# A change to a kernel

A Trainium2 kernel in raw Bass. Each change is traced through the code before it is run; then its result is given, and at the end why.

## The inputs

From the reference program:

~~~python
kernel_name = 'mk_xattn_ffn_d1_seqx_r2_7a6f9c'
~~~

The reference program's inputs, by name, type and shape:

~~~text
x: float32 [8, 1024, 512]
ctx_2048: float32 [8, 1601, 1024]
mask_BxS2_if0: int32 [8, 1601]
L0_xattn_W_in: float32 [512, 512]
L0_xattn_b_in: float32 [512]
L0_xattn_g_res: float32 [512]
L0_xattn_g_init: float32 [1024]
L0_ffn_Wq: float32 [512, 512]
L0_ffn_Wk: float32 [512, 512]
L0_ffn_Wv: float32 [512, 512]
L0_ffn_Wqa: float32 [512, 64]
L0_ffn_Wqb: float32 [64, 512]
L0_ffn_Wka: float32 [512, 64]
L0_ffn_Wkb: float32 [64, 512]
L0_ffn_Wg1a: float32 [512, 16]
L0_ffn_Wg1b: float32 [16, 512]
L0_ffn_bg1: float32 [512]
L0_ffn_Wg2a: float32 [512, 16]
L0_ffn_Wg2b: float32 [16, 512]
L0_ffn_bg2: float32 [512]
L0_ffn_We: float32 [512, 4]
L0_ffn_Wga: float32 [512, 64]
L0_ffn_Wgb: float32 [64, 512]
L0_ffn_norm_w: float32 [64]
L0_ffn_Wo: float32 [512, 512]
~~~

## The kernel

This version passes the check below. Parts that the changes do not touch are left out, as marked.

~~~python
import math
from contextlib import ExitStack
import concourse.bass as bass
from concourse import mybir
ALU = mybir.AluOpType
ACT = mybir.ActivationFunctionType
AX = mybir.AxisListType
F32 = mybir.dt.float32
BF16 = mybir.dt.bfloat16
I32 = mybir.dt.int32
F32R = mybir.dt.float32r
LOOP_FROM, UNROLL = 4, 2
P = 128
D = 512
KC = D // P
H, DK = 8, 64
PAIRS = H // 2
NE = 4
SLOTS = 1 + NE
LORA, GLR = 64, 16
LN_EPS = 1e-5
RMS_EPS = 1e-5
NORMALIZER = 16.0
SCALE = DK ** -0.5
LOGP = -0.001
B_COEF = math.exp(LOGP)
WEIGHTS = 2 + 3 * KC
SELECTED = 12
SMALL = 5 + 5 + 5 + 2
LN_A = math.log(-math.expm1(LOGP))
def xattn_ffn(nc, x, ctx_in, lens, w_in, b_in, g_res, g_init, wq, wk, wv, wqa, wqb, wka, wkb,
              wg1a, wg1b, bg1, wg2a, wg2b, bg2, we, wga, wgb, norm_w, wo, out):
    B, S, _ = x.shape
    PLEN, DG = ctx_in.shape[1], ctx_in.shape[2]
    TB = S // P
    NT = B * TB
    LC = -(-PLEN // P)
    LCF = PLEN // P
    TAIL = PLEN - LCF * P
    NCOL = B * LC
# ... lines 41 to 44 left out
    with stack:
        def sb(name, shape, dt=F32):
            return stack.enter_context(nc.sbuf_tensor(name, shape, dt))
        def sem(name):
            return stack.enter_context(nc.semaphore(name))
        bank = [stack.enter_context(nc.psum_tensor(f"bank{i}", [P, D], F32)) for i in range(8)]
# ... lines 51 to 62 left out
        keep = sb("keep", [P, NT + UNROLL])
        wq_hi, wk_hi, wv_hi, w_in_hi = (sb(n, [P, KC, D], F32R) for n in ("wq_hi", "wk_hi", "wv_hi", "w_in_hi"))
        wq_lo, wk_lo, wv_lo, w_in_lo = (sb(n, [P, KC, D], F32R) for n in ("wq_lo", "wk_lo", "wv_lo", "w_in_lo"))
        wo_s = sb("wo_s", [P, KC, D])
        low_hi, low_lo = (sb(n, [P, KC, 2 * P + NE], F32R) for n in ("low_hi", "low_lo"))
        we_s = sb("we_s", [P, KC, NE])
        w_up_hi, w_up_lo = (sb(n, [P, 2, D], F32R) for n in ("w_up_hi", "w_up_lo"))
        g_res_s = sb("g_res_s", [P, KC])
        b_in_s = sb("b_in_s", [P, D])
        g_init_s = sb("g_init_s", [P, D])
# ... lines 73 to 88 left out
        rs2 = sb("rs2", [P, 2])
        xhat_hi = sb("xhat_hi", [P, KC, P], F32R)
        xhat_lo = sb("xhat_lo", [P, KC, P], F32R)
        tri_bound = sb("tri_bound", [P, P], BF16)
        dist = sb("dist", [P, P])
        decay_w = sb("decay_w", [P, P])
        dist_p = decay_w
        carry_y = sb("carry_y", [P, P])
        in_past = sb("in_past", [P, P])
        w_depool, w_carry = decay_w, carry_y
        depool = sb("depool", [P, 2, D])
        resid = sb("resid", [P, D])
        x1 = sb("x1", [P, D])
        xn_hi = sb("xn_hi", [P, KC, P], F32R)
        xn_lo = sb("xn_lo", [P, KC, P], F32R)
# ... lines 104 to 121 left out
        q1 = sb("q1", [P, D])
        k1 = sb("k1", [P, D])
        q2 = sb("q2", [P, D])
        v = sb("v", [P, 2, D])
        v_e = sb("v_e", [P, NE, D])
        gate_l = sb("gate_l", [P, 3, D])
        g_norm = sb("g_norm", [P, D])
# ... lines 129 to 131 left out
        k2_exp = sb("k2_exp", [P, D])
        k2_sum = sb("k2_sum", [P, H])
        k2_rec = sb("k2_rec", [P, H])
        k2_fac = sb("k2_fac", [P, H])
        e1p = sb("e1p", [P, D])
        e1m = sb("e1m", [P, D])
        e2p = sb("e2p", [P, D])
        e2m = sb("e2m", [P, D])
        dec = sb("dec", [P, 2, 2, PAIRS, SLOTS])
        dec_first = sb("dec_first", [P, 2, PAIRS, SLOTS])
        kt1 = sb("kt1", [P, 2, D])
        kt2 = sb("kt2", [P, D])
        q1_t = sb("q1_t", [P, PAIRS, P])
        k1_t = sb("k1_t", [P, PAIRS, P])
        q2_t = sb("q2_t", [P, PAIRS, P])
        k2_t = sb("k2_t", [P, PAIRS, P])
        att1 = sb("att1", [P, 2, PAIRS, P])
        att2 = sb("att2", [P, 2, PAIRS, P])
        state = sb("state", [P, PAIRS, SLOTS, DK])
# ... lines 151 to 153 left out
        o_rs = sb("o_rs", [P, H])
        o_n = sb("o_n", [P, D])
        o_sq = o_n
        o_t = sb("o_t", [P, KC, P])
        ctx_bin = o_n[:, :].bitcast(BF16)
        ones, mean_of, mean_of_q = mask2[:, 0, :], mask2[:, 1, :], cum_mat2[:, :]
        lens_rows = in_past[:, :].bitcast(I32)
# ... lines 161 to 168 left out
        ends = scratch[1][:, 1, 0:NCOL].rearrange("p (b c) -> p b c", b=B)
        wrapped = scratch[1][:, 2, 0:NCOL]
        hi_no = scratch[1][:, 3, 0:NCOL]
        w_stage = [[g_norm, q2, q1, k1], [x1, e1p, e1m, e2p], [o, resid, q1_t[:, :, :].rearrange("p a t -> p (a t)"), k2_exp]]
        w_low = kt1[:, :, :].rearrange("p a n -> p (a n)").rearrange("p (c n) -> p c n", c=KC)
        w_in_rows = ctx[:, :, :].rearrange("p a n -> p (a n)").rearrange("p (c n) -> p c n", c=KC)
        lo_no = scratch[2][:, 0, 0:NCOL]
# ... lines 176 to 178 left out
        before = scratch[3][:, 0, 0:NT].rearrange("p (b t) -> p b t", b=B)
# ... lines 180 to 214 left out
        res_out = [sem(f"res_out{j}") for j in range(2)]
        def moved(eng, semaphores, tile, par):
            if not isinstance(tile, int) or tile >= 0:
                eng.wait_ge(semaphores[par], (tile - par) * 8 + 16)
        def at(eng, semaphore, tile):
            if isinstance(tile, int):
                if tile < 0:
                    return
                tile = min(tile, NT - 1)
            eng.wait_ge(semaphore, tile + 1)
        def summed(eng, tile, parts=2 * NE + 1):
            eng.wait_ge(s["o_sum"], (2 * NE + 1) * tile + parts)
        def heads(a):
            return a.rearrange("p (h d) -> p h d", h=H)
        def over_heads(col):
            return col.unsqueeze(2).to_broadcast([P, H, DK])
        def run(eng, step):
            for i in range(LOOP_FROM):
                step(i, i % UNROLL)
            with eng.Fori(LOOP_FROM, NT, UNROLL) as i:
                for u in range(UNROLL):
                    step(i + u, u)
            for i in range(NT, NT + 2):
                step(i, i % UNROLL)
        def live(tile):
            return not isinstance(tile, int) or 0 <= tile < NT
        block = stack.enter_context(nc.Block())
        @block.sync
        def _(sp):
            sp.wait_ge(s["consts_made"], 1)
            for b in range(B):
                sp.dma_start(lens_i[b * LCF:(b + 1) * LCF, :],
                             lens[b, 0:LCF * P].rearrange("(c k) -> c k", k=P)).then_inc(s["lens_in"], 16)
            sp.dma_start(lens_i[B * LCF:NCOL, 0:TAIL], lens[:, LCF * P:PLEN]).then_inc(s["lens_in"], 16)
            for dst, src in ((w_in_rows, w_in), (wo_s, wo)):
                sp.dma_start(dst[:, :, :], src.rearrange("(c p) n -> p c n", p=P)).then_inc(s["weights_in"], 16)
            for stage, src in zip(w_stage, (wq, wk, wv)):
                for k in range(KC):
                    sp.dma_start(stage[k][:, :], src[k * P:(k + 1) * P, :]).then_inc(s["weights_in"], 16)
            def load_x(t, par):
                at(sp, s["resid_made"], t - 2)
                sp.dma_start(xs[:, par, :], x_rows[bass.ds(t * P, P), :]).then_inc(x_in[par], 16)
            def load_ctx(t, par):
                at(sp, s["dep_made"], t - 2)
                at(sp, s["ctx_sq"], t - 2)
                row = sp.value_load(first_row[0:1, bass.ds(t, 1)], min_val=0, max_val=B * PLEN - P)
                sp.dma_start(ctx[:, par, :], ctx_rows[bass.ds(row, P), :]).then_inc(ctx_loaded[par], 16)
            load_x(0, 0)
            sp.wait_ge(s["tables_ready"], 1)
            sp.wait_ge(s["w_in_turned"], 1)
            load_ctx(0, 0)
            def step(i, u):
                if not isinstance(i, int) or i + 1 < NT:
                    load_ctx(i + 1, 1 - u)
                    load_x(i + 1, 1 - u)
                if live(i - 2):
                    at(sp, s["res_made"], i - 2)
                    sp.dma_start(out_rows[bass.ds((i - 2) * P, P), :], x1_late[:, u, :]).then_inc(res_out[u], 16)
            for i in range(LOOP_FROM):
                step(i, i % 2)
            with sp.Fori(LOOP_FROM, NT - 2, 2) as i:
                for u in range(2):
                    step(i + u, u)
            for i in range(NT - 2, NT + 2):
                step(i, i % 2)
            for par in range(2):
                moved(sp, res_out, NT - 2 + par, par)
        @block.gpsimd
        def _(pool):
# ... lines 284 to 296 left out
            g.memset(keep[:, :], 1.0)
            g.memset(w_low[:, :, :], 0.0)
            g.memset(state[:, :, :, :], 0.0)
            g.memset(depool[:, 1, :], 0.0)
            g.iota(row_no[:, :], pattern=[[0, 1]], base=1, channel_multiplier=1,
                   allow_small_or_imprecise_dtypes=True)
            g.iota(rank[:, :], pattern=[[-1, NE]], base=NE, channel_multiplier=0,
# ... lines 304 to 308 left out
            g.iota(row_start, pattern=[[PLEN, B], [0, TB]], base=0, channel_multiplier=0,
                   allow_small_or_imprecise_dtypes=True).then_inc(s["consts_made"], 1)
            pool.wait_ge(s["consts_made"], 1)
            done = 0
            def then(ins):
                nonlocal done
                done += 1
                ins.then_inc(s["consts_selected"], 1)
                pool.wait_ge(s["consts_selected"], done)
# ... lines 318 to 337 left out
            def step(i, u):
# ... lines 339 to 352 left out
                if live(a):
# ... lines 354 to 356 left out
                    moved(pool, res_out, b - 2, pb)
                    g.tensor_tensor(xs[:, pa, :], xs[:, pa, :], b_in_s[:, :], ALU.add).then_inc(s["xb_made"], 1)
                if live(c):
                    at(pool, s["sig_made"], c)
                    at(pool, s["g_normed"], c)
                    at(pool, s["o_gated_made"], c - 1)
                    g.tensor_tensor(g_silu[:, :], g_norm[:, :], sig, ALU.mult).then_inc(s["silu_made"], 1)
                if live(c):
                    for j, one, two in ((0, s["a1e_masked"], s["a2e_masked"]), (1, s["a1o_masked"], s["a2o_masked"])):
# ... lines 366 to 369 left out
                if live(b):
                    if not live(a):
                        at(pool, s["x1_made"], b)
                        moved(pool, res_out, b - 2, pb)
                    g.tensor_copy(x1_late[:, pb, :], x1[:, :]).then_inc(s["x1_moved"], 1)
                if live(c):
                    at(pool, s["o_sq_made"], c)
# ... lines 377 to 380 left out
                if live(b):
# ... lines 382 to 384 left out
                    at(pool, s["k1_turned"], b - 1)
                    g.tensor_tensor(kt1[:, pb, :], k1[:, :], e1m[:, :], ALU.mult).then_inc(s["kt1_made"], 1)
                    at(pool, s["gt2_exped"], b)
                    at(pool, s["k2_exped"], b)
                    at(pool, s["kt2_made"], b - 1)
                    g.tensor_tensor(e2m[:, :], k2_exp[:, :], e2m[:, :], ALU.mult).then_inc(s["k2d_made"], 1)
                if live(a):
                    at(pool, s["dep_copied"], a)
                    at(pool, s["x1_made"], a - 1)
                    g.tensor_tensor(resid[:, :], depool[:, pa, :], g_init_s[:, :], ALU.mult).then_inc(s["dep_scaled"], 1)
                    at(pool, s["dep_scaled"], a)
                    at(pool, s["xb_made"], a)
                    g.tensor_tensor(resid[:, :], resid[:, :], xs[:, pa, :], ALU.add).then_inc(s["resid_made"], 1)
                    at(pool, s["x1_var"], a)
                    g.tensor_tensor(rs2[:, pa:pa + 1], var2[:, :], minus_half[:, 0:1], ALU.pow).then_inc(s["x1_rs"], 1)
                if live(c):
                    at(pool, s["state_added"], c)
# ... lines 402 to 406 left out
        def _(act):
            sc = nc.scalar
            sc.preload_act_table_set("natural_log_exp_and_others")
            sc.dma_start(g_res_s[:, :], g_res.rearrange("(c p) -> p c", p=P),
                         allow_slow_non_contiguous=True).then_inc(s["small_in"], 16)
            sc.dma_start(b_in_s[:, :], b_in.unsqueeze(0).to_broadcast([P, D])).then_inc(s["small_in"], 16)
            sc.dma_start(g_init_s[:, :], g_init[0:D].unsqueeze(0).to_broadcast([P, D])).then_inc(s["small_in"], 16)
            sc.dma_start(norm_s[:, :], norm_w.unsqueeze(0).to_broadcast([P, DK])).then_inc(s["small_in"], 16)
            sc.dma_start(we_s[:, :, :], we.rearrange("(c p) n -> p c n", p=P)).then_inc(s["small_in"], 16)
            act.wait_ge(s["consts_made"], 1)
            for c0, w, src in ((0, LORA, wqa), (LORA, LORA, wka), (P, LORA, wga), (P + 64, GLR, wg1a),
                               (P + 96, GLR, wg2a)):
                sc.dma_start(w_low[:, :, c0:c0 + w], src.rearrange("(c p) n -> p c n", p=P)).then_inc(s["small_in"], 16)
            for r0, h, src in ((0, 0, wqb), (64, 0, wkb), (0, 1, wgb), (64, 1, wg1b), (96, 1, wg2b)):
                sc.dma_start(w_up_rows[r0:r0 + src.shape[0], h, :], src).then_inc(s["small_in"], 16)
            for r0, src in ((64 + GLR, bg1), (96 + GLR, bg2)):
                sc.dma_start(w_up_rows[r0:r0 + 1, 1, :], src.unsqueeze(0)).then_inc(s["small_in"], 16)
            act.wait_ge(s["small_in"], 16 * SMALL)
            sc.copy(w_up_hi[:, :, :], w_up_rows[:, :, :]).then_inc(s["weights_rounded"], 1)
            for n, (stage, hi) in enumerate(zip(w_stage, (wq_hi, wk_hi, wv_hi))):
                for k in range(KC):
                    act.wait_ge(s["centred"], n * KC + k + 1)
                    sc.copy(hi[:, k, :], stage[k][:, :]).then_inc(s["weights_rounded"], 1)
            act.wait_ge(s["centred"], 3 * KC + 1)
            sc.copy(low_hi[:, :, 0:2 * P], w_low)
            sc.copy(low_hi[:, :, 2 * P:2 * P + NE], we_s[:, :, :]).then_inc(s["weights_rounded"], 1)
            def step(i, u):
                a, b, c = i, i - 1, i - 2
                pa, pb, pc = u, 1 - u, u
                if live(a):
                    moved(act, ctx_loaded, a, pa)
                    at(act, s["ctx_var"], a - 1)
                    at(act, s["o_turned"], a - 3)
                    sc.activation(ctx_bin, ctx[:, pa, :], ACT.Square, accum_out=ctx_ss[:, :]).then_inc(s["ctx_sq"], 1)
                if live(b):
                    at(act, s["l_sub_made"], b)
# ... lines 443 to 452 left out
                if live(a):
                    at(act, s["xhat_turned"], a)
                    at(act, s["w_made"], a - 1)
                    sc.copy(xhat_hi[:, :, :], bank[0][:, :].rearrange("p (c t) -> p c t", c=KC)).then_inc(s["xhat_t_made"], 1)
                    at(act, s["dist_pos"], a)
                    at(act, s["dep_made"], a - 1)
                    sc.activation(decay_w[:, :], dist_p[:, :], ACT.Exp, scale=LN_A).then_inc(s["decay_made"], 1)
                    sc.activation(carry_y[96:P, :], dist[96:P, :], ACT.Exp, scale=LN_A,
                                  bias=carry_bias[96:P, :]).then_inc(s["carry_made"], 1)
                if live(b):
                    at(act, s["q1_made"], b)
                    at(act, s["qt1_made"], b - 1)
                    sc.mul(q1[:, :], bank[7][:, :], rs2[:, pb:pb + 1]).then_inc(s["q1_copied"], 1)
                    at(act, z_min[2], b)
                    sc.activation(gate_l[:, 2, :], gate_l[:, 2, :], ACT.Exp).then_inc(z_exp[2], 1)
                    at(act, z_exp[2], b)
# ... lines 469 to 471 left out
                    at(act, s["qt2_made"], b - 1)
                    sc.mul(q2[:, :], bank[4][:, :], fac_q[:, 0:1]).then_inc(s["q2_copied"], 1)
                    at(act, s["k1_made"], b)
                    at(act, s["kt1_made"], b - 1)
                    sc.mul(k1[:, :], bank[3][:, :], rs2[:, pb:pb + 1]).then_inc(s["k1_copied"], 1)
                    at(act, z_min[0], b)
                    sc.activation(gate_l[:, 0, :], gate_l[:, 0, :], ACT.Exp).then_inc(z_exp[0], 1)
                    at(act, z_exp[0], b)
# ... lines 480 to 484 left out
                    at(act, s["k2_subbed"], b)
                    sc.activation(k2_exp[:, :], k2_exp[:, :], ACT.Exp).then_inc(s["k2_exped"], 1)
                    at(act, l_made[2], b)
                    at(act, s["silu_made"], b - 1)
                    sc.activation(sig, gate_l[:, 2, :], ACT.Exp, scale=-1.0).then_inc(s["sig_made"], 1)
                if live(b):
                    at(act, s["gt1_made"], b)
                    at(act, s["q1_turned"], b - 1)
                    at(act, s["kt1_made"], b - 1)
                    sc.activation(e1p[:, :], bank[0][:, :], ACT.Exp)
                    sc.activation(e1m[:, :], bank[0][:, :], ACT.Exp, scale=-1.0).then_inc(s["gt1_exped"], 1)
                    at(act, s["gt2_made"], b)
                    at(act, s["q2_turned"], b - 1)
# ... lines 498 to 503 left out
                    sc.activation(o_sq[:, :], o[:, :], ACT.Square).then_inc(s["o_sq_made"], 1)
                if live(a):
                    at(act, s["dep_made"], a)
                    at(act, s["dep_scaled"], a - 2)
                    sc.copy(depool[:, pa, :], bank[5][:, :]).then_inc(s["dep_copied"], 1)
                if live(b):
                    at(act, s["v_made"], b)
                    at(act, s["kvd_made"], b - 2)
# ... lines 512 to 523 left out
                    for j in range(2):
                        last = sc.activation(dv[:, :, j, 1:SLOTS],
                                      bank[2][:, 8:8 + 2 * PAIRS * NE].rearrange("p (a j s) -> p a j s", a=PAIRS, j=2)[:, :, j, :],
                                      ACT.Exp)
                    last.then_inc(s["dec_exped"], 1)
                if live(c):
                    at(act, s["o_turned"], c)
                    at(act, s["y_made"], c - 1)
                    sc.copy(o_t[:, :, :], bank[4][:, :].rearrange("p (c t) -> p c t", c=KC)).then_inc(s["o_t_made"], 1)
                if live(b):
                    at(act, s["q1_turned"], b)
                    at(act, s["o_made"], b - 1)
                    sc.copy(q1_t[:, :, :], bank[3][:, :].rearrange("p (a t) -> p a t", a=PAIRS)).then_inc(s["q1_t_made"], 1)
                    at(act, s["k1_turned"], b)
                    sc.copy(k1_t[:, :, :], bank[6][:, :].rearrange("p (a t) -> p a t", a=PAIRS)).then_inc(s["k1_t_made"], 1)
                if live(b):
                    at(act, s["q2_turned"], b)
                    sc.copy(q2_t[:, :, :], bank[5][:, :].rearrange("p (a t) -> p a t", a=PAIRS)).then_inc(s["q2_t_made"], 1)
                if live(a):
                    at(act, s["xn_turned"], a)
                    at(act, s["v_made"], a - 1)
                    turned = bank[1][:, :].rearrange("p (c t) -> p c t", c=KC)
                    sc.copy(xn_hi[:, :, :], turned).then_inc(s["xn_hi_made"], 1)
                if live(b):
                    at(act, s["k2_turned"], b)
                    sc.copy(k2_t[:, :, :], bank[0][:, :].rearrange("p (a t) -> p a t", a=PAIRS)).then_inc(s["k2_t_made"], 1)
            run(act, step)
        @block.tensor
        def _(pe):
# ... lines 553 to 558 left out
            mm(bank[1][:, 0:NCOL], triu[:, :], lens_t, start=True, stop=True)
            mm(bank[2][:, 0:NCOL], ones, lens_t, start=True, stop=True).then_inc(s["lens_summed"], 1)
            for b in range(B):
                pe.wait_ge(s["hot_ready"], b + 1)
# ... lines 563 to 566 left out
            pe.wait_ge(s["counts_ready"], 1)
            mm(bank[4][:, 0:NT], ones, bound[:, 0:NT], start=True, stop=True).then_inc(s["totals_ready"], 1)
            pe.wait_ge(s["weights_in"], 16 * WEIGHTS)
            for n, (stage, mean) in enumerate(zip(w_stage, (mean_of_q, mean_of, mean_of))):
                for k in range(KC):
# ... lines 572 to 589 left out
            def rows(j):
                return slice(DK * j, DK * j + DK)
            def turn(bk, src):
                for k in range(KC):
                    last = te.transpose(bank[bk][:, k * P:(k + 1) * P], src[:, k * P:(k + 1) * P], ident[:, :])
                return last
            def product(bk, lhs_t, w):
                for k in range(KC):
                    last = mm(bank[bk][:, :], lhs_t[:, k, :], w[:, k, :], start=(k == 0), stop=(k == KC - 1))
                return last
            def times(dst, x_hi, x_lo, w_hi, w_lo, k):
                mm(dst, x_hi[:, k, :], w_hi[:, k, :], start=(k == 0), stop=False)
                mm(dst, x_hi[:, k, :], w_lo[:, k, :], start=False, stop=False)
                return mm(dst, x_lo[:, k, :], w_hi[:, k, :], start=False, stop=(k == KC - 1))
            def step(i, u):
                a, b, c = i, i - 1, i - 2
                pa, pb, pc = u, 1 - u, u
                def attention(kt, qt, bk, pr):
                    for j in range(2):
                        last = mm(bank[bk + j][:, pr * P:(pr + 1) * P], kt[rows(j), pr, :], qt[rows(j), pr, :],
                                  start=True, stop=True)
                    return last
                if live(c):
                    at(pe, s["q1_t_made"], c)
                    at(pe, s["k1_t_made"], c)
                    for pr in range(PAIRS):
                        last = attention(k1_t, q1_t, 3, pr)
                    last.then_inc(s["a1_made"], 1)
                if live(b):
                    at(pe, s["xn_lo_made"], b)
# ... lines 620 to 623 left out
                if live(c):
                    at(pe, s["q2_t_made"], c)
                    at(pe, s["k2_t_made"], c)
                    at(pe, s["o_t_made"], c - 1)
                    for pr in range(PAIRS):
                        last = attention(k2_t, q2_t, 5, pr)
                    last.then_inc(s["a2_made"], 1)
                if live(b):
                    at(pe, s["low_out"], b)
# ... lines 633 to 636 left out
                if live(a):
                    moved(pe, x_in, a, pa)
                    at(pe, s["k2_t_made"], a - 2)
                    turn(0, xs[:, pa]).then_inc(s["xhat_turned"], 1)
                    at(pe, s["tri_made"], a)
                    at(pe, s["xn_lo_made"], a - 1)
                    mm(bank[1][:, 0:P], ones_b[:, :], tri_bound[:, :], start=True, stop=True).then_inc(s["cum_made"], 1)
                if live(b):
                    at(pe, s["x1_made"], b)
# ... lines 646 to 648 left out
                def head_cols(pr, j):
                    return slice((2 * pr + j) * DK, (2 * pr + j + 1) * DK)
                def dense(j):
                    for pr in range(PAIRS):
                        last = mm(bank[6][:, head_cols(pr, j)], q1_t[rows(j), pr, :], state[rows(j), pr, 0, :],
                                  start=(j == 0 and pr == 0), stop=(j == 1), skip_group_check=True)
                    return last
                def own(pr, j):
                    mm(bank[6][:, head_cols(pr, j)], att1[:, j, pr, :], v[:, pc, head_cols(pr, j)],
                       start=False, stop=(j == 0), skip_group_check=True)
                def routed(half, banks):
                    for pr in (2 * half, 2 * half + 1):
                        for j in range(2):
                            last = mm(bank[banks[j]][:, (pr % 2) * NE * DK:(pr % 2 + 1) * NE * DK], q2_t[rows(j), pr, :],
                                      state[rows(j), pr, 1:SLOTS, :], start=True, stop=True)
                    return last
                def up(half, parts):
                    for n, (x_part, w_part) in enumerate(((up_hi, w_up_hi), (up_hi, w_up_lo), (up_lo, w_up_hi))):
                        for bk, at_row, height in parts:
                            last = mm(bank[bk][:, :], x_part[at_row:at_row + height, half * P:(half + 1) * P],
                                      w_part[at_row:at_row + height, half, :], start=(n == 0), stop=(n == 2))
                    return last
# ... lines 671 to 677 left out
                def keys_and_own(k):
                    if live(b):
                        last = times(bank[3][:, :], xn_hi, xn_lo, wk_hi, wk_lo, k)
                        if k == KC - 1:
                            last.then_inc(s["k1_made"], 1)
                    if live(c):
                        if k % 2 == 0:
                            pe.wait_ge(s["att_summed"], 2 * c + 1 + k // 2)
                        own(2 * (k % 2), k // 2)
                        own(2 * (k % 2) + 1, k // 2)
# ... lines 688 to 713 left out
                if live(b):
                    at(pe, l_made[0], b)
                    mm(bank[0][:, :], cum_mat[:, :], gate_l[:, 0, :], start=True, stop=True).then_inc(s["gt1_made"], 1)
                if live(c):
                    at(pe, s["q2_copied"], c + 1)
                    at(pe, s["k2_subbed"], c + 1)
                    routed(1, (4, 5)).then_inc(s["o_made"], 1)
                if live(b):
                    at(pe, l_made[1], b)
                    mm(bank[1][:, :], cum_mat2[:, :], gate_l[:, 1, :], start=True, stop=True).then_inc(s["gt2_made"], 1)
                if live(b):
                    if live(c):
# ... lines 726 to 741 left out
                if live(a):
                    at(pe, s["dep_w_made"], a)
                    at(pe, s["dep_copied"], a - 1)
                    mm(bank[5][:, :], w_depool[:, :], ctx[:, pa, 0:D], start=True, stop=False)
                    mm(bank[5][:, :], w_carry[96:P, :], depool[96:P, 1 - pa, :], start=False, stop=True,
                       tile_position=(96, 0)).then_inc(s["dep_made"], 1)
                if live(c):
                    for bk, prs, made in ((4, (0, 1), s["kv0_made"]), (5, (2, 3), s["kv1_made"])):
# ... lines 750 to 761 left out
                for k in range(KC):
                    if k == KC - 1 and live(c):
                        at(pe, s["o_n_made"], c)
                        at(pe, s["kv0_added"], c)
                        turn(4, o_n).then_inc(s["o_turned"], 1)
                    if live(a):
                        last = times(bank[7][:, :], xhat_hi, xhat_lo, w_in_hi, w_in_lo, k)
                        if k == KC - 1:
                            last.then_inc(s["w_made"], 1)
                    if live(c):
                        for j in range(2):
# ... lines 773 to 776 left out
                if live(b):
                    at(pe, s["qt1_made"], b)
                    at(pe, s["v_copied"], b)
                    turn(3, e1p).then_inc(s["q1_turned"], 1)
                    at(pe, s["kt1_made"], b)
                    at(pe, s["state_added"], b - 1)
                    turn(6, kt1[:, pb]).then_inc(s["k1_turned"], 1)
                if live(b):
                    at(pe, s["qt2_made"], b)
                    at(pe, s["dep_copied"], b + 1)
                    at(pe, s["kv1_added"], b - 1)
                    turn(5, e2p).then_inc(s["q2_turned"], 1)
                if live(c):
                    at(pe, s["o_t_made"], c)
                    at(pe, s["dec_exped"], c + 1)
                    product(2, o_t, wo_s).then_inc(s["y_made"], 1)
                if live(a):
                    at(pe, s["x1_made"], a)
                    at(pe, s["gt2_exped"], a - 1)
                    turn(1, x1).then_inc(s["xn_turned"], 1)
                if live(b):
                    at(pe, s["kt2_made"], b)
                    at(pe, s["gt1_exped"], b)
                    turn(0, kt2).then_inc(s["k2_turned"], 1)
            run(pe, step)
        @block.vector
        def _(dve):
            ve = nc.vector
            n = 0
            def then(ins):
                nonlocal n
                n += 1
                ins.then_inc(s["prologue_step"], 1)
                dve.wait_ge(s["prologue_step"], n)
# ... lines 811 to 816 left out
            def by_batch(ap):
                return ap[:, 0:B * LCF].rearrange("p (b c) -> p b c", b=B), ap[:, B * LCF:NCOL].unsqueeze(2)
# ... lines 819 to 854 left out
            for k in range(KC):
                ve.scalar_tensor_tensor(w_stage[0][k][:, :], w_stage[0][k][:, :], SCALE, bank[0][:, :], ALU.mult,
                                        ALU.subtract).then_inc(s["centred"], 1)
            for w in (1, 2):
                dve.wait_ge(s["means_made"], w + 1)
                for k in range(KC):
                    ve.tensor_tensor(w_stage[w][k][:, :], w_stage[w][k][:, :], bank[w][:, :],
                                     ALU.subtract).then_inc(s["centred"], 1)
            dve.wait_ge(s["means_made"], 4)
            ve.tensor_tensor(w_low, w_low, bank[3][:, 0:2 * P].unsqueeze(1).to_broadcast([P, KC, 2 * P]), ALU.subtract)
            ve.tensor_tensor(we_s[:, :, :], we_s[:, :, :],
                             bank[3][:, 2 * P:2 * P + NE].unsqueeze(1).to_broadcast([P, KC, NE]),
                             ALU.subtract).then_inc(s["centred"], 1)
            for w, (stage, hi, lo) in enumerate(zip(w_stage, (wq_hi, wk_hi, wv_hi), (wq_lo, wk_lo, wv_lo))):
                for k in range(KC):
                    dve.wait_ge(s["weights_rounded"], w * KC + k + 2)
                    ve.tensor_tensor(lo[:, k, :], stage[k][:, :], hi[:, k, :].bitcast(F32), ALU.subtract)
            ve.tensor_tensor(w_up_lo[:, :, :], w_up_rows[:, :, :], w_up_hi[:, :, :].bitcast(F32), ALU.subtract)
            dve.wait_ge(s["weights_rounded"], 3 * KC + 2)
            ve.tensor_tensor(low_lo[:, :, 0:2 * P], w_low, low_hi[:, :, 0:2 * P].bitcast(F32), ALU.subtract)
            then(ve.tensor_tensor(low_lo[:, :, 2 * P:2 * P + NE], we_s[:, :, :],
                                  low_hi[:, :, 2 * P:2 * P + NE].bitcast(F32), ALU.subtract))
            dve.wait_ge(s["small_in"], 16 * SMALL)
            ve.tensor_scalar(g_init_s[:, :], g_init_s[:, :], B_COEF, None, ALU.mult)
            dve.wait_ge(s["w_in_turned"], 1)
            for k in range(KC):
# ... lines 881 to 893 left out
            def step(i, u):
                a, b, c = i, i - 1, i - 2
                pa, pb, pc = u, 1 - u, u
                if live(a):
                    moved(dve, x_in, a, pa)
                    ve.bn_stats(stat[:, :], xs[:, pa, :]).then_inc(s["x_stats"], 1)
                    at(dve, s["cum_made"], a - 1)
                    ve.tensor_scalar(tri_bound[:, :], triu_b[:, :], bound[:, bass.ds(a, 1)], None,
# ... lines 902 to 1055 left out
                    ve.tensor_tensor(e1p[:, :], q1[:, :], e1p[:, :], ALU.mult).then_inc(s["qt1_made"], 1)
# ... lines 1057 to 1085 left out
                if live(b):
# ... lines 1087 to 1092 left out
                    at(dve, s["kv1_made"], b - 1)
                    ve.tensor_tensor(heads(kt2[:, :]), heads(e2m[:, :]), over_heads(k2_fac[:, :]),
                                     ALU.mult).then_inc(s["kt2_made"], 1)
                if live(a):
                    at(dve, s["w_made"], a)
                    at(dve, s["resid_made"], a)
                    at(dve, s["x1_moved"], a - 1)
                    at(dve, s["xn_turned"], a - 1)
                    ve.scalar_tensor_tensor(x1[:, :], bank[7][:, :], rs_a[:, 0:1], resid[:, :], ALU.mult,
                                            ALU.add).then_inc(s["x1_made"], 1)
                    at(dve, s["x1_made"], a)
                    ve.bn_stats(stat2[:, :], x1[:, :]).then_inc(s["x1_stats"], 1)
                    at(dve, s["x1_stats"], a)
                    at(dve, s["x1_var"], a - 1)
                    ve.memset(idle[:, :], 0.0)
                    ve.bn_aggr(mv2[:, :], stat2[:, :]).then_inc(s["x1_mean"], 1)
                    at(dve, s["x1_mean"], a)
                    at(dve, s["x1_rs"], a - 1)
                    ve.tensor_scalar(var2[:, :], mv2[:, 1:2], LN_EPS, None, ALU.add).then_inc(s["x1_var"], 1)
                if live(c):
                    at(dve, s["y_made"], c)
                    at(dve, s["x1_moved"], c)
                    ve.tensor_tensor(x1_late[:, pc, :], bank[2][:, :], x1_late[:, pc, :], ALU.add).then_inc(s["res_made"], 1)
                if live(a):
                    at(dve, s["xn_hi_made"], a)
                    ve.tensor_tensor(xn_lo[:, :, :], bank[1][:, :].rearrange("p (c t) -> p c t", c=KC),
                                     xn_hi[:, :, :].bitcast(F32), ALU.subtract).then_inc(s["xn_lo_made"], 1)
            run(dve, step)
_INS = ['x', 'ctx_2048', 'mask_BxS2_if0', 'L0_xattn_W_in', 'L0_xattn_b_in', 'L0_xattn_g_res', 'L0_xattn_g_init',
        'L0_ffn_Wq', 'L0_ffn_Wk', 'L0_ffn_Wv', 'L0_ffn_Wqa', 'L0_ffn_Wqb', 'L0_ffn_Wka', 'L0_ffn_Wkb',
        'L0_ffn_Wg1a', 'L0_ffn_Wg1b', 'L0_ffn_bg1', 'L0_ffn_Wg2a', 'L0_ffn_Wg2b', 'L0_ffn_bg2', 'L0_ffn_We',
        'L0_ffn_Wga', 'L0_ffn_Wgb', 'L0_ffn_norm_w', 'L0_ffn_Wo']
def kernel(**inputs):
# ... lines 1126 to 1130 left out
    for name in _INS:
        a = np.ascontiguousarray(inputs[name])
        arrays[f"in_{name}"] = a
        args.append(nc.dram_tensor(f"in_{name}", a.shape, mybir.dt.from_np(a.dtype), kind="ExternalInput").ap())
    out = nc.dram_tensor("out", inputs["x"].shape, F32, kind="ExternalOutput").ap()
# ... lines 1136 to 1139 left out
~~~

## The check

Each version is built for the chip and then run in the instruction-level simulator with its race detector on. The run must end, and the outputs must be finite and agree with the reference within bounds. A version can fail by a data race, a semaphore race, a deadlock, NaN or inf, wrong values, a read of memory that it has not written, or a refusal by the build. The simulator fills memory that was never written with NaN and refuses most reads of bytes that still belong to an earlier tile. The race detector takes semaphore waits and drains, with what follows from them, as order. Queue order serves between TensorE's matmuls and transposes, except in the row-tile case below; on another engine it does not order a compute instruction's write after an earlier compute instruction's read, whatever the distance. It also counts as data races, when nothing orders them, two engines on one PSUM bank and 32-partition quadrant, reads included; two matmuls from different row tiles of one tiling mode into one bank and quadrant; and two Pool instructions in which different Q7 cores both read or both write the same 16 partitions, the cores being counted from each operand's start partition. A wait on an engine's compute instruction covers its earlier compute instructions. Most reads of SBUF or PSUM bytes last written under another tensor's name are refused, padding included.

## Change 1, to the kernel above

~~~diff
--- before.py
+++ after.py
@@ -24,7 +24,7 @@
 SCALE = DK ** -0.5
 LOGP = -0.001
 B_COEF = math.exp(LOGP)
-WEIGHTS = 2 + 3 * KC
+WEIGHTS = 1 + 3 * KC
 SELECTED = 12
 SMALL = 5 + 5 + 5 + 2
 LN_A = math.log(-math.expm1(LOGP))
@@ -63,7 +63,7 @@
         keep = sb("keep", [P, NT + UNROLL])
         wq_hi, wk_hi, wv_hi, w_in_hi = (sb(n, [P, KC, D], F32R) for n in ("wq_hi", "wk_hi", "wv_hi", "w_in_hi"))
         wq_lo, wk_lo, wv_lo, w_in_lo = (sb(n, [P, KC, D], F32R) for n in ("wq_lo", "wk_lo", "wv_lo", "w_in_lo"))
-        wo_s = sb("wo_s", [P, KC, D])
+        wo_hi, wo_lo = (sb(n, [P, KC, D], F32R) for n in ("wo_hi", "wo_lo"))
         low_hi, low_lo = (sb(n, [P, KC, 2 * P + NE], F32R) for n in ("low_hi", "low_lo"))
         we_s = sb("we_s", [P, KC, NE])
         w_up_hi, w_up_lo = (sb(n, [P, 2, D], F32R) for n in ("w_up_hi", "w_up_lo"))
@@ -89,6 +89,7 @@
         rs2 = sb("rs2", [P, 2])
         xhat_hi = sb("xhat_hi", [P, KC, P], F32R)
         xhat_lo = sb("xhat_lo", [P, KC, P], F32R)
+        o_t_hi, o_t_lo = xhat_hi, xhat_lo
         tri_bound = sb("tri_bound", [P, P], BF16)
         dist = sb("dist", [P, P])
         decay_w = sb("decay_w", [P, P])
@@ -96,8 +97,7 @@
         carry_y = sb("carry_y", [P, P])
         in_past = sb("in_past", [P, P])
         w_depool, w_carry = decay_w, carry_y
-        depool = sb("depool", [P, 2, D])
-        resid = sb("resid", [P, D])
+        depool = sb("depool", [P, D])
         x1 = sb("x1", [P, D])
         xn_hi = sb("xn_hi", [P, KC, P], F32R)
         xn_lo = sb("xn_lo", [P, KC, P], F32R)
@@ -135,6 +135,7 @@
         k2_fac = sb("k2_fac", [P, H])
         e1p = sb("e1p", [P, D])
         e1m = sb("e1m", [P, D])
+        resid = e1m
         e2p = sb("e2p", [P, D])
         e2m = sb("e2m", [P, D])
         dec = sb("dec", [P, 2, 2, PAIRS, SLOTS])
@@ -142,9 +143,9 @@
         kt1 = sb("kt1", [P, 2, D])
         kt2 = sb("kt2", [P, D])
         q1_t = sb("q1_t", [P, PAIRS, P])
-        k1_t = sb("k1_t", [P, PAIRS, P])
+        k1_t = q1[:, :].rearrange("p (a t) -> p a t", a=PAIRS)
         q2_t = sb("q2_t", [P, PAIRS, P])
-        k2_t = sb("k2_t", [P, PAIRS, P])
+        k2_t = k1[:, :].rearrange("p (a t) -> p a t", a=PAIRS)
         att1 = sb("att1", [P, 2, PAIRS, P])
         att2 = sb("att2", [P, 2, PAIRS, P])
         state = sb("state", [P, PAIRS, SLOTS, DK])
@@ -154,7 +155,6 @@
         o_rs = sb("o_rs", [P, H])
         o_n = sb("o_n", [P, D])
         o_sq = o_n
-        o_t = sb("o_t", [P, KC, P])
         ctx_bin = o_n[:, :].bitcast(BF16)
         ones, mean_of, mean_of_q = mask2[:, 0, :], mask2[:, 1, :], cum_mat2[:, :]
         lens_rows = in_past[:, :].bitcast(I32)
@@ -169,7 +169,7 @@
         ends = scratch[1][:, 1, 0:NCOL].rearrange("p (b c) -> p b c", b=B)
         wrapped = scratch[1][:, 2, 0:NCOL]
         hi_no = scratch[1][:, 3, 0:NCOL]
-        w_stage = [[g_norm, q2, q1, k1], [x1, e1p, e1m, e2p], [o, resid, q1_t[:, :, :].rearrange("p a t -> p (a t)"), k2_exp]]
+        w_stage = [[g_norm, q2, q1, k1], [x1, e1p, e1m, e2p], [o, kt2, q1_t[:, :, :].rearrange("p a t -> p (a t)"), k2_exp]]
         w_low = kt1[:, :, :].rearrange("p a n -> p (a n)").rearrange("p (c n) -> p c n", c=KC)
         w_in_rows = ctx[:, :, :].rearrange("p a n -> p (a n)").rearrange("p (c n) -> p c n", c=KC)
         lo_no = scratch[2][:, 0, 0:NCOL]
@@ -224,6 +224,8 @@
             eng.wait_ge(semaphore, tile + 1)
         def summed(eng, tile, parts=2 * NE + 1):
             eng.wait_ge(s["o_sum"], (2 * NE + 1) * tile + parts)
+        def split(eng, tile, parts):
+            eng.wait_ge(s["o_t_made"], 2 * tile + parts)
         def heads(a):
             return a.rearrange("p (h d) -> p h d", h=H)
         def over_heads(col):
@@ -246,8 +248,7 @@
                 sp.dma_start(lens_i[b * LCF:(b + 1) * LCF, :],
                              lens[b, 0:LCF * P].rearrange("(c k) -> c k", k=P)).then_inc(s["lens_in"], 16)
             sp.dma_start(lens_i[B * LCF:NCOL, 0:TAIL], lens[:, LCF * P:PLEN]).then_inc(s["lens_in"], 16)
-            for dst, src in ((w_in_rows, w_in), (wo_s, wo)):
-                sp.dma_start(dst[:, :, :], src.rearrange("(c p) n -> p c n", p=P)).then_inc(s["weights_in"], 16)
+            sp.dma_start(w_in_rows, w_in.rearrange("(c p) n -> p c n", p=P)).then_inc(s["weights_in"], 16)
             for stage, src in zip(w_stage, (wq, wk, wv)):
                 for k in range(KC):
                     sp.dma_start(stage[k][:, :], src[k * P:(k + 1) * P, :]).then_inc(s["weights_in"], 16)
@@ -263,6 +264,7 @@
             sp.wait_ge(s["tables_ready"], 1)
             sp.wait_ge(s["w_in_turned"], 1)
             load_ctx(0, 0)
+            sp.dma_start(v_e[:, :, :], wo.rearrange("(c p) n -> p c n", p=P)).then_inc(s["weights_in"], 16)
             def step(i, u):
                 if not isinstance(i, int) or i + 1 < NT:
                     load_ctx(i + 1, 1 - u)
@@ -297,7 +299,7 @@
             g.memset(keep[:, :], 1.0)
             g.memset(w_low[:, :, :], 0.0)
             g.memset(state[:, :, :, :], 0.0)
-            g.memset(depool[:, 1, :], 0.0)
+            g.memset(depool[:, :], 0.0)
             g.iota(row_no[:, :], pattern=[[0, 1]], base=1, channel_multiplier=1,
                    allow_small_or_imprecise_dtypes=True)
             g.iota(rank[:, :], pattern=[[-1, NE]], base=NE, channel_multiplier=0,
@@ -391,7 +393,8 @@
                 if live(a):
                     at(pool, s["dep_copied"], a)
                     at(pool, s["x1_made"], a - 1)
-                    g.tensor_tensor(resid[:, :], depool[:, pa, :], g_init_s[:, :], ALU.mult).then_inc(s["dep_scaled"], 1)
+                    at(pool, s["kt1_made"], a - 1)
+                    g.tensor_tensor(resid[:, :], depool[:, :], g_init_s[:, :], ALU.mult).then_inc(s["dep_scaled"], 1)
                     at(pool, s["dep_scaled"], a)
                     at(pool, s["xb_made"], a)
                     g.tensor_tensor(resid[:, :], resid[:, :], xs[:, pa, :], ALU.add).then_inc(s["resid_made"], 1)
@@ -430,6 +433,8 @@
             act.wait_ge(s["centred"], 3 * KC + 1)
             sc.copy(low_hi[:, :, 0:2 * P], w_low)
             sc.copy(low_hi[:, :, 2 * P:2 * P + NE], we_s[:, :, :]).then_inc(s["weights_rounded"], 1)
+            act.wait_ge(s["weights_in"], 16 * (WEIGHTS + 1))
+            sc.copy(wo_hi[:, :, :], v_e[:, :, :]).then_inc(s["weights_rounded"], 1)
             def step(i, u):
                 a, b, c = i, i - 1, i - 2
                 pa, pb, pc = u, 1 - u, u
@@ -453,6 +458,7 @@
                 if live(a):
                     at(act, s["xhat_turned"], a)
                     at(act, s["w_made"], a - 1)
+                    at(act, s["y_made"], a - 3)
                     sc.copy(xhat_hi[:, :, :], bank[0][:, :].rearrange("p (c t) -> p c t", c=KC)).then_inc(s["xhat_t_made"], 1)
                     at(act, s["dist_pos"], a)
                     at(act, s["dep_made"], a - 1)
@@ -462,6 +468,7 @@
                 if live(b):
                     at(act, s["q1_made"], b)
                     at(act, s["qt1_made"], b - 1)
+                    at(act, s["a1_made"], b - 1)
                     sc.mul(q1[:, :], bank[7][:, :], rs2[:, pb:pb + 1]).then_inc(s["q1_copied"], 1)
                     at(act, z_min[2], b)
                     sc.activation(gate_l[:, 2, :], gate_l[:, 2, :], ACT.Exp).then_inc(z_exp[2], 1)
@@ -473,6 +480,7 @@
                     sc.mul(q2[:, :], bank[4][:, :], fac_q[:, 0:1]).then_inc(s["q2_copied"], 1)
                     at(act, s["k1_made"], b)
                     at(act, s["kt1_made"], b - 1)
+                    at(act, s["a2_made"], b - 1)
                     sc.mul(k1[:, :], bank[3][:, :], rs2[:, pb:pb + 1]).then_inc(s["k1_copied"], 1)
                     at(act, z_min[0], b)
                     sc.activation(gate_l[:, 0, :], gate_l[:, 0, :], ACT.Exp).then_inc(z_exp[0], 1)
@@ -491,6 +499,7 @@
                     at(act, s["gt1_made"], b)
                     at(act, s["q1_turned"], b - 1)
                     at(act, s["kt1_made"], b - 1)
+                    at(act, s["x1_made"], b)
                     sc.activation(e1p[:, :], bank[0][:, :], ACT.Exp)
                     sc.activation(e1m[:, :], bank[0][:, :], ACT.Exp, scale=-1.0).then_inc(s["gt1_exped"], 1)
                     at(act, s["gt2_made"], b)
@@ -504,8 +513,8 @@
                     sc.activation(o_sq[:, :], o[:, :], ACT.Square).then_inc(s["o_sq_made"], 1)
                 if live(a):
                     at(act, s["dep_made"], a)
-                    at(act, s["dep_scaled"], a - 2)
-                    sc.copy(depool[:, pa, :], bank[5][:, :]).then_inc(s["dep_copied"], 1)
+                    at(act, s["dep_scaled"], a - 1)
+                    sc.copy(depool[:, :], bank[5][:, :]).then_inc(s["dep_copied"], 1)
                 if live(b):
                     at(act, s["v_made"], b)
                     at(act, s["kvd_made"], b - 2)
@@ -528,25 +537,27 @@
                     last.then_inc(s["dec_exped"], 1)
                 if live(c):
                     at(act, s["o_turned"], c)
-                    at(act, s["y_made"], c - 1)
-                    sc.copy(o_t[:, :, :], bank[4][:, :].rearrange("p (c t) -> p c t", c=KC)).then_inc(s["o_t_made"], 1)
+                    at(act, s["w_made"], a)
+                    sc.copy(o_t_hi[:, :, :], bank[4][:, :].rearrange("p (c t) -> p c t", c=KC)).then_inc(s["o_t_made"], 1)
                 if live(b):
                     at(act, s["q1_turned"], b)
                     at(act, s["o_made"], b - 1)
                     sc.copy(q1_t[:, :, :], bank[3][:, :].rearrange("p (a t) -> p a t", a=PAIRS)).then_inc(s["q1_t_made"], 1)
                     at(act, s["k1_turned"], b)
-                    sc.copy(k1_t[:, :, :], bank[6][:, :].rearrange("p (a t) -> p a t", a=PAIRS)).then_inc(s["k1_t_made"], 1)
+                    at(act, s["qt1_made"], b)
+                    sc.copy(k1_t, bank[6][:, :].rearrange("p (a t) -> p a t", a=PAIRS)).then_inc(s["k1_t_made"], 1)
                 if live(b):
                     at(act, s["q2_turned"], b)
                     sc.copy(q2_t[:, :, :], bank[5][:, :].rearrange("p (a t) -> p a t", a=PAIRS)).then_inc(s["q2_t_made"], 1)
+                if live(b):
+                    at(act, s["k2_turned"], b)
+                    at(act, s["kt1_made"], b)
+                    sc.copy(k2_t, bank[0][:, :].rearrange("p (a t) -> p a t", a=PAIRS)).then_inc(s["k2_t_made"], 1)
                 if live(a):
                     at(act, s["xn_turned"], a)
                     at(act, s["v_made"], a - 1)
                     turned = bank[1][:, :].rearrange("p (c t) -> p c t", c=KC)
                     sc.copy(xn_hi[:, :, :], turned).then_inc(s["xn_hi_made"], 1)
-                if live(b):
-                    at(act, s["k2_turned"], b)
-                    sc.copy(k2_t[:, :, :], bank[0][:, :].rearrange("p (a t) -> p a t", a=PAIRS)).then_inc(s["k2_t_made"], 1)
             run(act, step)
         @block.tensor
         def _(pe):
@@ -593,10 +604,6 @@
                 for k in range(KC):
                     last = te.transpose(bank[bk][:, k * P:(k + 1) * P], src[:, k * P:(k + 1) * P], ident[:, :])
                 return last
-            def product(bk, lhs_t, w):
-                for k in range(KC):
-                    last = mm(bank[bk][:, :], lhs_t[:, k, :], w[:, k, :], start=(k == 0), stop=(k == KC - 1))
-                return last
             def times(dst, x_hi, x_lo, w_hi, w_lo, k):
                 mm(dst, x_hi[:, k, :], w_hi[:, k, :], start=(k == 0), stop=False)
                 mm(dst, x_hi[:, k, :], w_lo[:, k, :], start=False, stop=False)
@@ -624,7 +631,6 @@
                 if live(c):
                     at(pe, s["q2_t_made"], c)
                     at(pe, s["k2_t_made"], c)
-                    at(pe, s["o_t_made"], c - 1)
                     for pr in range(PAIRS):
                         last = attention(k2_t, q2_t, 5, pr)
                     last.then_inc(s["a2_made"], 1)
@@ -743,7 +749,7 @@
                     at(pe, s["dep_w_made"], a)
                     at(pe, s["dep_copied"], a - 1)
                     mm(bank[5][:, :], w_depool[:, :], ctx[:, pa, 0:D], start=True, stop=False)
-                    mm(bank[5][:, :], w_carry[96:P, :], depool[96:P, 1 - pa, :], start=False, stop=True,
+                    mm(bank[5][:, :], w_carry[96:P, :], depool[96:P, :], start=False, stop=True,
                        tile_position=(96, 0)).then_inc(s["dep_made"], 1)
                 if live(c):
                     for bk, prs, made in ((4, (0, 1), s["kv0_made"]), (5, (2, 3), s["kv1_made"])):
@@ -786,18 +792,20 @@
                     at(pe, s["dep_copied"], b + 1)
                     at(pe, s["kv1_added"], b - 1)
                     turn(5, e2p).then_inc(s["q2_turned"], 1)
-                if live(c):
-                    at(pe, s["o_t_made"], c)
-                    at(pe, s["dec_exped"], c + 1)
-                    product(2, o_t, wo_s).then_inc(s["y_made"], 1)
+                if live(b):
+                    at(pe, s["kt2_made"], b)
+                    at(pe, s["gt1_exped"], b)
+                    turn(0, kt2).then_inc(s["k2_turned"], 1)
                 if live(a):
                     at(pe, s["x1_made"], a)
                     at(pe, s["gt2_exped"], a - 1)
                     turn(1, x1).then_inc(s["xn_turned"], 1)
-                if live(b):
-                    at(pe, s["kt2_made"], b)
-                    at(pe, s["gt1_exped"], b)
-                    turn(0, kt2).then_inc(s["k2_turned"], 1)
+                if live(c):
+                    split(pe, c, 2)
+                    at(pe, s["dec_exped"], c + 1)
+                    for k in range(KC):
+                        last = times(bank[2][:, :], o_t_hi, o_t_lo, wo_hi, wo_lo, k)
+                    last.then_inc(s["y_made"], 1)
             run(pe, step)
         @block.vector
         def _(dve):
@@ -874,6 +882,8 @@
             ve.tensor_tensor(low_lo[:, :, 0:2 * P], w_low, low_hi[:, :, 0:2 * P].bitcast(F32), ALU.subtract)
             then(ve.tensor_tensor(low_lo[:, :, 2 * P:2 * P + NE], we_s[:, :, :],
                                   low_hi[:, :, 2 * P:2 * P + NE].bitcast(F32), ALU.subtract))
+            dve.wait_ge(s["weights_rounded"], 3 * KC + 3)
+            then(ve.tensor_tensor(wo_lo[:, :, :], v_e[:, :, :], wo_hi[:, :, :].bitcast(F32), ALU.subtract))
             dve.wait_ge(s["small_in"], 16 * SMALL)
             ve.tensor_scalar(g_init_s[:, :], g_init_s[:, :], B_COEF, None, ALU.mult)
             dve.wait_ge(s["w_in_turned"], 1)
@@ -1093,6 +1103,10 @@
                     at(dve, s["kv1_made"], b - 1)
                     ve.tensor_tensor(heads(kt2[:, :]), heads(e2m[:, :]), over_heads(k2_fac[:, :]),
                                      ALU.mult).then_inc(s["kt2_made"], 1)
+                if live(c):
+                    split(dve, c, 1)
+                    ve.tensor_tensor(o_t_lo[:, :, :], bank[4][:, :].rearrange("p (c t) -> p c t", c=KC),
+                                     o_t_hi[:, :, :].bitcast(F32), ALU.subtract).then_inc(s["o_t_made"], 1)
                 if live(a):
                     at(dve, s["w_made"], a)
                     at(dve, s["resid_made"], a)
@@ -1109,14 +1123,14 @@
                     at(dve, s["x1_mean"], a)
                     at(dve, s["x1_rs"], a - 1)
                     ve.tensor_scalar(var2[:, :], mv2[:, 1:2], LN_EPS, None, ALU.add).then_inc(s["x1_var"], 1)
+                if live(a):
+                    at(dve, s["xn_hi_made"], a)
+                    ve.tensor_tensor(xn_lo[:, :, :], bank[1][:, :].rearrange("p (c t) -> p c t", c=KC),
+                                     xn_hi[:, :, :].bitcast(F32), ALU.subtract).then_inc(s["xn_lo_made"], 1)
                 if live(c):
                     at(dve, s["y_made"], c)
                     at(dve, s["x1_moved"], c)
                     ve.tensor_tensor(x1_late[:, pc, :], bank[2][:, :], x1_late[:, pc, :], ALU.add).then_inc(s["res_made"], 1)
-                if live(a):
-                    at(dve, s["xn_hi_made"], a)
-                    ve.tensor_tensor(xn_lo[:, :, :], bank[1][:, :].rearrange("p (c t) -> p c t", c=KC),
-                                     xn_hi[:, :, :].bitcast(F32), ALU.subtract).then_inc(s["xn_lo_made"], 1)
             run(dve, step)
 _INS = ['x', 'ctx_2048', 'mask_BxS2_if0', 'L0_xattn_W_in', 'L0_xattn_b_in', 'L0_xattn_g_res', 'L0_xattn_g_init',
         'L0_ffn_Wq', 'L0_ffn_Wk', 'L0_ffn_Wv', 'L0_ffn_Wqa', 'L0_ffn_Wqb', 'L0_ffn_Wka', 'L0_ffn_Wkb',
~~~

### Trace

1. Hunks in order.
 - `WEIGHTS` 14 to 13.
 - `wo_s` becomes `wo_hi`, `wo_lo` (F32R).
 - `o_t_hi, o_t_lo = xhat_hi, xhat_lo`.
 - `depool` loses its parity; `resid = e1m`.
 - `k1_t` becomes a view of `q1`, `k2_t` of `k1`; `o_t` is dropped.
 - `w_stage[2][1]` becomes `kt2`.
 - `split` waits on `o_t_made` at two counts per tile.
 - SP: `wo` goes to `v_e` after `w_in_turned`.
 - Pool: whole `depool` memset, and a `kt1_made` wait before `resid`.
 - ACT: `wo_hi` copy; waits on `y_made`, `a1_made`, `a2_made`, `x1_made`, `dep_scaled`, `w_made`, `qt1_made`, `kt1_made`; the `k2_t` copy moves before `xn_hi`.
 - PE: `product` and one `o_t_made` wait go; `k2_turned` moves up; y is last and uses `times` in bank 2.
 - DVE: `wo_lo`, `o_t_lo`; `xn_lo` now precedes the `res_made` add.

2. Space and operands. Removed per partition: 8 KiB (`wo_s`) plus 2 KiB each for half of `depool`, `resid`, `k1_t`, `k2_t` and `o_t`, 18 KiB in all. Added: 16 KiB. The total shrinks. ACT and DVE both may read bank 4. The operands of the new `times` call are all F32R, of [P, KC, P] and [P, KC, D]. The new views keep their tensor's own name, so no read crosses names. `v_e` is [P, 4, D], matching `p c n` with c = 4.

3. `weights_in`. Initial increments: one for `w_in` and 12 stages, 13 × 16 = 208, which is PE's `16 * WEIGHTS`. The `wo` DMA brings 224, which is ACT's `16 * (WEIGHTS + 1)`. Can the late DMA help PE past 208 early? SP issues it after `sp.wait_ge(s["w_in_turned"], 1)`, and by its name and place that increment is PE's after its weight wait (lines 572 to 589 are left out). All three counts fit.

4. Prologue deadlock? DVE waits for `weights_rounded` 3 * KC + 3 = 15: one for `w_up_hi`, 12 stages, one for `low_hi`, one for `wo_hi`. ACT's 15th needs the DMA, which needs `tables_ready` and `w_in_turned`. DVE itself waits for `w_in_turned` later, and by its name and place that increment is PE's, not DVE's. The line that increments `tables_ready` is left out. PE's `totals_ready` comes before its weights, and DVE consumes the means only after lines 819 to 854, which fits tables finished before the new wait. No printed line closes a cycle.

5. `v_e` and `kt2` as staging. DVE reads `v_e` inside `then(...)`, so the read is finished before the loop; loop writes of `v_e` come after V, which needs DVE's `xn_lo`. `kt2` is read by ACT (`weights_rounded`) and by DVE, covered by a later `then`, before DVE writes it at step 1. Each is read after its DMA under its own name.

6. `o_t_hi` over `xhat_hi`. Step 2 has a=2, c=0. ACT waits `o_turned` 0 and `w_made` 2, so PE has finished reading xhat of tile 2. DVE's reads for `xhat_lo` precede that product. Next step, a=3: ACT waits `y_made` for `a - 3` = 0 before `xhat_hi`. DVE ended step 2 with `at(dve, s["y_made"], c)`, so its next `xhat_lo` is also later. At step NT the `live(a)` waits vanish; `w_made` clamps to NT-1, and `o_turned` NT-2 is a PE instruction behind y of NT-3, so the overwrite is ordered.

7. Could `o_t_made` be met by the wrong increments? Tile 0: ACT brings 1, DVE waits 1 and brings 2, PE waits 2. Tile 1: ACT's increment follows `o_turned` 1, which PE issues after y of tile 0, itself behind `split(pe, 0, 2)`. So 3 cannot come early. The order is the same in the tail. A left-out waiter with the old count would be weaker, but none is printed.

8. Bank 4 now has a second reader. DVE reads it after ACT's increment, so the readers do not overlap. PE writes it next in a1 of step i+1 (`attention(k1_t, q1_t, 3, pr)` covers banks 3 and 4), after the y of step i with `split(pe, c, 2)`. The removed wait before a2 is subsumed by this.

9. `resid` in `e1m`. Pool's `kt1` for b reads it, then `at(pool, s["kt1_made"], a - 1)` waits for exactly that tile. ACT writes `e1m` for b=i in step i+1 after `x1_made` of b, DVE's read of `resid`. At a=0 the wait is skipped, but the prologue readers are behind ACT's `dep_copied` and the depool inputs. The lifetimes do not overlap.

10. `depool` single. PE reads tile a-1 before `dep_made` a; ACT waits that and `dep_scaled` a-1, then writes. PE's next read waits `dep_copied` a-1. The first read sees the memset zeros. Pool's `dep_scaled` of i-1 needs only step i-1 results, so no cycle arises.

11. `k1_t` in `q1`: DVE's read is closed by `qt1_made` b, and the next `q1` write by `a1_made` b-1. `k2_t` in `k1`: Pool's read is closed by `kt1_made` b, and the next write by `a2_made` b-1. Both PE attentions stand early in step i and need only `_t_made` of step i-1.

12. New orders, middle step i=5. PE: `q2_turned`, `k2_turned` (needs `kt2_made`, before DVE's `o_t_lo`), `xn_turned` (needs `x1_made`, after `o_t_lo`), y. ACT: `o_t_hi` needs `o_turned` and `w_made`, both earlier on PE; then the turned copies, then `xn_hi`. DVE: `o_t_lo`, x1, `xn_lo`, then y's add. Every edge points forward, so this tail cannot lock.

13. Does anything depend on `xn_lo_made` covering the bank 2 read? Formerly the add came first, so PE's opening `xn_lo_made` wait implied it. Now the add follows. PE's next bank 2 write must wait for `res_made` or for a DVE result of the next step. The bank and waits of the low product (620 to 623, 633 to 636) are left out, so this cannot be decided. The first printed writes of bank 0 and bank 1 in a step wait for `k2_t_made` and `xn_lo_made`, and neither needs the add. The Trainium skill's PSUM page makes a same bank and quadrant collision an error, so this is the riskiest place.

14. Values. The y product becomes hi·hi + hi·lo + lo·hi, as in the other projections, with `start` at k == 0 and `stop` at KC-1. The two parts are rounded and residual of the same bank 4 data.

15. Weighing. No printed line gives a fault. The riskiest visible access is `o_t_hi` over `xhat_hi`, closed by `w_made` and `y_made` a-3. The residual risks are the unseen bank 2 wait and the place of `tables_ready`. The forecast is a pass, with a data race as the alternative.

Verdict before the run: it passes the check (chance of passing: 69 in 100).

### Result

The version passed the check. It also gave the right result on a Trainium2 chip.

## Why change 1 passed

A near version failed with a semaphore race:

~~~text
SemaphoreRace: SP (I-77) increments semaphore 102:weights_in from 208 to 224 and is not ordered after PE (I-1411)'s wait for it >= 208, which can be met by SP (I-62) (incremented it to 16), SP (I-63) (incremented it to 32), SP (I-64) (incremented it to 48), SP (I-65) (incremented it to 64), SP (I-66) (incremented it to 80), SP (I-67) (incremented it to 96), SP (I-68) (incremented it to 112), SP (I-69) (incremented it to 128), SP (I-70) (incremented it to 144), SP (I-71) (incremented it to 160), SP (I-72) (incremented it to 176), SP (I-73) (incremented it to 192), SP (I-74) (incremented it to 208) and also by SP (I-63) (incremented it to 32), SP (I-64) (incremented it to 48), SP (I-65) (incre [cut]
~~~

From that version to this one:

~~~diff
--- before.py
+++ after.py
@@ -263,7 +263,7 @@
             load_x(0, 0)
             sp.wait_ge(s["tables_ready"], 1)
-            sp.dma_start(v_e[:, :, :], wo.rearrange("(c p) n -> p c n", p=P)).then_inc(s["weights_in"], 16)
             sp.wait_ge(s["w_in_turned"], 1)
             load_ctx(0, 0)
+            sp.dma_start(v_e[:, :, :], wo.rearrange("(c p) n -> p c n", p=P)).then_inc(s["weights_in"], 16)
             def step(i, u):
                 if not isinstance(i, int) or i + 1 < NT:
~~~

The place most easily broken is the extra `weights_in` increment. The first 13 loads (one of `w_in`, 12 stages) bring 13 × 16 = 208, the value PE waits for with `pe.wait_ge(s["weights_in"], 16 * WEIGHTS)`. The late load of `wo` into `v_e` raises it from 208 to 224, and only ACT's `16 * (WEIGHTS + 1)` asks for that.

In the near version that load stood before `sp.wait_ge(s["w_in_turned"], 1)`, behind `tables_ready` alone. The message names the pair: SP I-77 raises the semaphore from 208 to 224 and is not ordered after PE I-1411's wait for 208. So `tables_ready` did not put the load behind PE's wait, and the message, cut at its end, begins a second list of increments, without I-62, that could also meet that wait. The DMA page of the Trainium skill describes the matching hazard on the chip: two DMAs in flight on one semaphore can fill a count before the earlier one has landed.

Here the load stands after the `w_in_turned` wait. The line that increments `w_in_turned` is left out, but that wait is the only semaphore wait the load was moved behind (`load_ctx(0, 0)` waits for none at tile 0), and the race is gone, so it gives the missing order. The rule, for DMA increments on one semaphore, is that an increment which a `>=` wait did not count must be ordered after that wait or after the increments that the wait counted; the message reports a case with neither. The moved line is the only difference between the two versions.

The trace in hindsight. The forecast was right. Step 3 decided it: it asked whether the late DMA could help PE past 208 and closed that with the `w_in_turned` wait, the line at issue in the near run. It rested on lines 572 to 589, left out, for who increments that semaphore. Recounted: 13 loads, 208 and 224; 1 + 12 + 1 + 1 = 15 for `weights_rounded`; 18 KiB removed, 16 KiB added.

Step 4 guessed at the increment of `tables_ready`; the pass settles that no deadlock occurred. Step 13's doubt about the bank 2 writer rested on left-out lines; the pass settles that the checker found no race there.

To carry over. When a late DMA is added to a semaphore that another engine awaits at an earlier count, check that its issue is ordered after that wait, or after the completion of the DMAs that the wait counts, not merely after some other prologue semaphore.
